# A change to a kernel

A Trainium2 kernel in Tile. Each change is traced through the code before it is run; then its result is given, and at the end why.

## The inputs

From the reference program:

~~~python
kernel_name = 'mk_hybrid_d1_jaxref_r4_43a904'
~~~

The reference program's inputs, by name, type and shape:

~~~text
L0_attn_a_x: float32 [2, 1024, 512]
L0_attn_a_W_qkv: float32 [1536, 512]
L0_attn_a_b_qkv: float32 [1536]
L0_attn_a_W_out: float32 [512, 512]
L0_attn_a_b_out: float32 [512]
L0_attn_b_w_qkv: float32 [512, 1536]
L0_attn_b_b_qkv: float32 [1536]
L0_attn_b_w_proj: float32 [512, 512]
L0_attn_b_b_proj: float32 [512]
L0_ffn_w_gate: float32 [2048, 512]
L0_ffn_w_up: float32 [2048, 512]
L0_ffn_w_down: float32 [512, 2048]
~~~

## The kernel

This version passes the check below. Parts that the changes do not touch are left out, as marked.

~~~python
from contextlib import ExitStack, nullcontext
import concourse.bass as bass
import concourse.tile as tile
from concourse import bass_isa, mybir
from concourse.masks import make_identity
from concourse._compat import with_exitstack
FP = mybir.dt.float32
HP = mybir.dt.float16
BF = mybir.dt.bfloat16
I32 = mybir.dt.int32
AF = mybir.ActivationFunctionType
ALU = mybir.AluOpType
AX = mybir.AxisListType
PSUM = bass.MemoryType.PSUM
DRAM = bass.MemoryType.DRAM
NB, S, C = 2, 1024, 512
HID = 2048
TB = 512
RS = 32.0 ** -0.5
NEG = -float(2.0 ** 100)
QKV_AT = [(-2.6, 0.5), (0.5, 2.2), (2.2, 5.0), (7.0, 11.5), (12.6, 16.2), (16.8, 20.2), (20.8, 24.2), (24.8, 28.2)]
S_AT, T_AT = (-1.4, -0.6), (0.1, 1.0)
RINGS = (7, 3)
LOAD_AT = -1.98
PREP2_AT = (5.0, 11.5)
SUM_J = 1
BUFS = {"xn": 2, "x1": 6, "v": 4, "p": 2, "phl": 2, "so": 3, "tmp": 2, "hl": 2, "ot": 5, "wa": 2, "gu": 3, "wd": 3, "th": 2, "gh": 4}
PREP_AT = (-1.0, 3.8)
FFN_AT = [(4, 0.0), (8, 0.9), (12, 1.55), (16, 2.9), (20, 3.55), (24, 4.9), (28, 5.55), (32, 6.9), (36, 8.01)]
QUEUES = {"split": "sync", "stage": "sync", "w1": "sync", "x": "sync", "wq": "sync", "qkst": "sync", "vst": "sync", "qkld": "sync", "vld": "sync", "mt": "sync", "wo": "sync", "wg": "sync", "wd": "sync", "out": "sync", "c": "sync"}
MANUAL = {mybir.EngineType.PE}
HI = "ap"
P_LN, P_EVAC, P_ATT, P_ATD, P_FIN = 100, 300, 200, 0, 100
XS = 1024.0
PSC = 16384.0
@with_exitstack
def tile_two_layers(ctx, tc, x, w1, bp1, bv1, bo1, w2, bp2, bv2, bo2, wgu, wd, out):
    nc = tc.nc
    pool = lambda name, bufs, **k: ctx.enter_context(tc.tile_pool(name=name, bufs=bufs, **k))
    cst = pool("cst", 1)
    lay = pool("lay", 1)
    ring = pool("ring", 1)
    st = pool("st", 2)
    xnp = pool("xn", BUFS["xn"])
    x1p = pool("x1", BUFS["x1"])
    xtp = pool("xt", 1)
    stp = pool("stg", 1)
    vp = pool("v", BUFS["v"])
    pp = pool("p", BUFS["p"])
    phl = pool("phl", BUFS["phl"])
    sop = pool("so", 1)
    tmp = pool("tmp", BUFS["tmp"])
    hlp = pool("hl", BUFS["hl"])
    otp = pool("ot", BUFS["ot"])
    wap = pool("wa", BUFS["wa"])
    gup = pool("gu", BUFS["gu"])
    wdp = pool("wd", BUFS["wd"])
    thp = pool("th", BUFS["th"])
    ghp = pool("gh", BUFS["gh"])
    drs = pool("drs", 1, space=DRAM)
# ... lines 61 to 65 left out
    QUEUE = {k: getattr(nc, v) for k, v in QUEUES.items()}
    ident = cst.tile([128, 128], FP, tag="ident", name="ident")
    make_identity(nc, ident)
    identh = cst.tile([128, 128], HP, tag="identh", name="identh")
    nc.gpsimd.tensor_copy(identh, ident)
    maskS = cst.tile([128, 640], BF, tag="maskS", name="maskS")
# ... lines 72 to 74 left out
    sel = cst.tile([8, 4, 32], HP, tag="sel", name="sel")
    nc.vector.tensor_tensor(sel, ident[0:8, 0:4].unsqueeze(2).to_broadcast([8, 4, 32]),
                            ident[0:8, 4:8].unsqueeze(2).to_broadcast([8, 4, 32]), ALU.add)
    psc = cst.tile([2, TB], HP, tag="psc", name="psc")
    nc.gpsimd.memset(psc, PSC)
    mhalf = cst.tile([128, 1], FP, tag="mhalf", name="mhalf")
    nc.gpsimd.memset(mhalf, -0.5)
    half = cst.tile([128, 1], FP, tag="half", name="half")
    nc.gpsimd.memset(half, 0.5)
    NK, NQ = RINGS
    kst = [ring.tile([128, 4, TB], HP, tag=f"k{i}", name=f"k{i}") for i in range(NK)]
    qst = [ring.tile([128, 4, TB], HP, tag=f"q{i}", name=f"q{i}") for i in range(NQ)]
    ws1 = drs.tile([8, 128, 2, 2, 512], HP, tag="ws1", name="ws1")
    ws2 = drs.tile([8, 128, 2, 2, 512], HP, tag="ws2", name="ws2")
    wsg = drs.tile([16, 128, 2, 2, 512], HP, tag="wsg", name="wsg")
    wsd = drs.tile([8, 128, 2, 2, 512], HP, tag="wsd", name="wsd")
    xmid = drs.tile([NB * S, C], FP, tag="xmid", name="xmid")
    def pow2(f, inv, a):
        n = a.shape[-1]
        t = st.tile([128, 4], FP, tag="p2", name="p2", bufs=2)
        nc.vector.tensor_scalar(t[:, :n], a, 1e-30, None, ALU.max)
        nc.vector.tensor_scalar(f.bitcast(I32), t[:, :n].bitcast(I32), 0x7F800000, None, ALU.bitwise_and)
        nc.vector.reciprocal(inv, f)
    def split_chunk(src, dst, sc, into=gup, tag="gu", hi="pp"):
        o = into.tile([128, 2, 2, 512], HP, tag=tag, name="wsplit")
        for sub in range(2):
            if hi[sub] == "a":
                nc.scalar.activation(o[:, sub, 0, :], src[:, sub, :], AF.Copy, scale=sc[sub])
            else:
                nc.gpsimd.tensor_scalar(o[:, sub, 0, :], src[:, sub, :], sc[sub], 0.0, ALU.mult, ALU.add)
            nc.vector.scalar_tensor_tensor(o[:, sub, 1, :], src[:, sub, :], sc[sub], o[:, sub, 0, :],
                                           ALU.mult, ALU.subtract)
        QUEUE["split"].dma_start(dst, o)
        return o
    def stage(src, c):
        t = wdp.tile([128, 2, 512], FP, tag="wd", name="wstage")
        QUEUE["stage"].dma_start(t, src[:, c * 1024:(c + 1) * 1024].rearrange("p (s n) -> p s n", s=2))
        return t
    def amax(dst, src):
        nc.vector.tensor_reduce(dst, src, AX.X, ALU.max, apply_absolute_value=True)
    def ssq(dst, src):
        j = tmp.tile([128, 512], FP, tag="t", name="sqj")
        for sub in range(2):
            nc.scalar.activation(j, src[:, sub, :], AF.Square, accum_out=dst[:, sub:sub + 1])
    def allmax(pk, n):
        ar = st.tile([128, 4], FP, tag="ar", name="ar")
        nc.gpsimd.partition_all_reduce(ar[:, 0:n], pk[:, 0:n], 128, bass_isa.ReduceOp.max)
        return ar
    def root(a):
        nc.gpsimd.tensor_tensor(a, a, half, ALU.pow)
    def attn_scales(am, bpt, L):
        pk = st.tile([128, 4], FP, tag="pk", name="pk")
        nc.vector.tensor_reduce(pk[:, 0:1], am[:, 0:12], AX.X, ALU.max)
        amax(pk[:, 1:2], bpt)
        ar = allmax(pk, 2)
        root(ar[:, 0:1])
        nc.vector.scalar_tensor_tensor(ar[:, 1:2], ar[:, 0:1], 512.0, ar[:, 1:2], ALU.mult, ALU.add)
        f = lay.tile([128, 2], FP, tag=f"f{L}", name=f"f{L}")
        inv = lay.tile([128, 2], FP, tag=f"inv{L}", name=f"inv{L}")
        pow2(f, inv, ar[:, 0:2])
        sc = lay.tile([128, 12], FP, tag=f"sc{L}", name=f"sc{L}")
# ... lines 136 to 145 left out
        bt = lay.tile([128, 8], FP, tag=f"bt{L}", name=f"bt{L}")
# ... lines 147 to 155 left out
    def out_scales(am, r, L):
        pk = st.tile([128, 4], FP, tag="pk", name="pko")
        nc.vector.tensor_reduce(pk[:, 0:1], am, AX.X, ALU.max)
        ar = allmax(pk, 1)
        root(ar[:, 0:1])
        f = lay.tile([128, 2], FP, tag=f"fo{L}", name=f"fo{L}")
        pow2(f[:, 0:1], f[:, 1:2], ar[:, 0:1])
        nc.vector.tensor_scalar(r["swo"], f[:, 1:2], 2.0 ** 13, None, ALU.mult)
        nc.vector.tensor_scalar(r["co"], r["fb"], f[:, 0:1], 2.0 ** -24, ALU.mult, ALU.mult)
    def load_bp(L):
        t = lay.tile([128, 12], FP, tag=f"bp{L}", name=f"bp{L}")
        nc.sync.dma_start(t, bp2 if L else bp1)
        return t
    def load_bv(L):
        r = rr[L]
        r["bv"] = lay.tile([128, 512], FP, tag="bv", name=f"bv{L}")
        nc.sync.dma_start(r["bv"], (bv2 if L else bv1).to_broadcast([128, 512]))
        nc.vector.tensor_scalar(r["bv"], r["bv"], r["s"], None, ALU.mult)
    def load_bo(L):
        rr[L]["bo"] = lay.tile([128, 512], FP, tag="bo", name=f"bo{L}")
        nc.sync.dma_start(rr[L]["bo"], (bo2 if L else bo1).to_broadcast([128, 512]))
    def view(t):
        return t.rearrange("p s n -> p (s n)").rearrange("p (s n) -> p s n", s=2)
    def load_attn1():
        bpt = load_bp(0)
        hold = []
        for c in range(8):
            if c < 4:
                t = vp.tile([128, 2, 512], FP, tag="v", name="w1v")
            else:
                t = pp.tile([128, 2, 512], FP, tag="pf", name="w1p") if c < 6 else \
                    wdp.tile([128, 2, 512], FP, tag="wd", name="w1d")
            QUEUE["w1"].dma_start(t, w1[:, c * 1024:(c + 1) * 1024].rearrange("p (s n) -> p s n", s=2))
            hold.append(t)
        return hold, bpt
    def scale_attn1(hold, bpt):
        am = lay.tile([128, 16], FP, tag="am", name="am1")
        for c in range(6):
            ssq(am[:, 2 * c:2 * c + 2], hold[c])
        r = attn_scales(am[:, 0:12], bpt, 0)
        for c in range(6, 8):
            ssq(am[:, 2 * c:2 * c + 2], hold[c])
        out_scales(am[:, 12:16], r, 0)
        r["ws"] = ws1
        return r
    def prep_attn2_units():
        u = []
        am = lay.tile([128, 16], FP, tag="am", name="am2")
        for c in range(8):
            u.append(lambda c=c: ssq(am[:, 2 * c:2 * c + 2], stage(w2, c)))
        def scales():
            r = attn_scales(am[:, 0:12], load_bp(1), 1)
            out_scales(am[:, 12:16], r, 1)
            r["ws"] = ws2
            rr[1] = r
        def split(c):
            k = rr[1]["swo"] if c >= 6 else rr[1]["sw"]
            split_chunk(stage(w2, c), ws2[c], (k, k))
        u.append(scales)
        for c in range(8):
            u.append(lambda c=c: split(c))
        return u
    def prep_ffn_units(rf):
        u = []
        for q in range(4):
            z = {}
            am = lay.tile([128, 2, 4], FP, tag=f"amf{q % 2}", name=f"amf{q}")
            amd = lay.tile([128, 4], FP, tag=f"amd{q % 2}", name=f"amd{q}")
            sc = lay.tile([128, 5], FP, tag=f"scf{q}", name=f"scf{q}")
            fd = lay.tile([128, 2], FP, tag=f"fd{q}", name=f"fd{q}")
            rf[q] = {"ct": sc[:, 3:4], "cd": sc[:, 4:5]}
            def load(q=q, z=z):
                t = stp.tile([128, 2, 2, 512], FP, tag="stg", name="wst2")
                z["t"] = [t[:, 0], t[:, 1]]
                for c in range(4):
                    src = wgu[:, (4 * q + c) * 1024:(4 * q + c + 1) * 1024].rearrange("p (s n) -> p s n", s=2)
                    if c < 2:
                        QUEUE["stage"].dma_start(z["t"][c], src)
                    else:
                        z["t"].append(stage(wgu, 4 * q + c))
            u.append(load)
            for c in range(4):
                u.append(lambda c=c, am=am, z=z: amax(am[:, :, c], z["t"][c]))
            def scales(am=am, sc=sc, q=q):
                pk = st.tile([128, 4], FP, tag="pk", name="pkf")
                nc.vector.tensor_reduce(pk[:, 0:2], am, AX.X, ALU.max)
                ar = allmax(pk, 2)
                f = lay.tile([128, 2], FP, tag=f"ff{q % 2}", name="ff")
                inv = lay.tile([128, 2], FP, tag=f"invf{q % 2}", name="invf")
                pow2(f, inv, ar[:, 0:2])
                nc.vector.tensor_scalar(sc[:, 0:2], inv, 2.0 ** 13, None, ALU.mult)
                nc.vector.tensor_scalar(sc[:, 3:4], f[:, 0:1], 2.0 ** -24, None, ALU.mult)
                nc.vector.tensor_scalar(sc[:, 4:5], f[:, 0:1], f[:, 1:2], 2.0 ** -8, ALU.mult, ALU.mult)
            u.append(scales)
            for c in range(4):
                u.append(lambda c=c, z=z, sc=sc, q=q: split_chunk(z["t"][c], wsg[4 * q + c], (sc[:, 0:1], sc[:, 1:2]),
                                                                  hi=HI))
            def down1(z=z, amd=amd, q=q):
                z["d"] = [stage(wd, 2 * q + c) for c in range(2)]
                for c in range(2):
                    ssq(amd[:, 2 * c:2 * c + 2], z["d"][c])
            def down2(z=z, amd=amd, sc=sc, fd=fd):
                pk = st.tile([128, 4], FP, tag="pk", name="pkd")
                nc.vector.tensor_reduce(pk[:, 0:1], amd, AX.X, ALU.max)
                ar = allmax(pk, 1)
                root(ar[:, 0:1])
                pow2(fd[:, 0:1], fd[:, 1:2], ar[:, 0:1])
                nc.vector.tensor_scalar(sc[:, 2:3], fd[:, 1:2], 2.0 ** 13, None, ALU.mult)
                nc.vector.tensor_scalar(sc[:, 4:5], sc[:, 4:5], fd[:, 0:1], None, ALU.mult)
            u += [down1, down2]
            for c in range(2):
                u.append(lambda c=c, z=z, sc=sc, q=q: split_chunk(z["d"][c], wsd[2 * q + c], (sc[:, 2:3], sc[:, 2:3]),
                                                                  hi=HI))
        return u
    def ahead(offset):
        return tc.high_priority(offset) if offset else nullcontext()
    def three(ps, lhs, rhs, n):
        m = 3 * n
        i = 0
        for k in range(n):
            if k:
                yield
            for a, b in ((0, 0), (0, 1), (1, 0)):
                nc.tensor.matmul(ps, lhsT=lhs(k, a), rhs=rhs(k, b), start=(i == 0), stop=(i == m - 1))
                i += 1
    def steps_of(w, n, f):
        it = []
        def step():
            if not it:
                it.append(f())
            next(it[0], None)
        return [(w / n, step)] * n
    def norm(src):
        with ahead(P_LN):
            s6 = st.tile([128, 6], FP, tag="s6", name="s6", bufs=3)
            nc.vector.bn_stats(s6, src)
            mv = st.tile([128, 2], FP, tag="mv", name="mv", bufs=3)
            nc.vector.bn_aggr(mv, s6)
            a = st.tile([128, 2], FP, tag="lna", name="lna", bufs=3)
            nc.vector.tensor_scalar(a[:, 0:1], mv[:, 0:1], -1.0, None, ALU.mult)
            nc.vector.tensor_scalar(a[:, 1:2], mv[:, 1:2], 1e-5, None, ALU.add)
            rs = st.tile([128, 1], FP, tag="lnr", name="lnr", bufs=3)
            nc.gpsimd.tensor_tensor(rs, a[:, 1:2], mhalf, ALU.pow)
            xn = xnp.tile([128, 512], FP, tag="xn", name="xn")
            nc.gpsimd.tensor_scalar(xn, src, a[:, 0:1], rs, ALU.add, ALU.mult)
        return xn
    def turn(xn, xT, tt):
        with ahead(P_LN):
            ps = psS.tile([128, 4, 128], FP, tag="s", name="psx")
            for k in range(4):
                nc.tensor.transpose(ps[:, k, :], xn[:, k * 128:(k + 1) * 128], ident)
            cols = slice(tt * 128, (tt + 1) * 128)
            nc.scalar.activation(xT[:, :, 0, cols], ps, AF.Copy, scale=XS)
            nc.vector.scalar_tensor_tensor(xT[:, :, 1, cols], ps, XS, xT[:, :, 0, cols], ALU.mult, ALU.subtract)
    steps = [(L, b, k) for L in range(2) for b in range(NB) for k in range(2)]
    K, Q, V, O, QD, VD = {}, {}, {}, {}, {}, {}
    def row0(n):
        L, b, k = steps[n]
        return b * S + k * TB
    def load_x(n, tt, into, tag):
        src = x if steps[n][0] == 0 else xmid
        xt = into.tile([128, 512], FP, tag=tag, name="xin")
        QUEUE["x"].dma_start(xt, src[row0(n) + tt * 128: row0(n) + (tt + 1) * 128, :])
        return xt
    def split(dst, t):
        nc.gpsimd.tensor_scalar(dst[:, 0, :], t, 1.0, 0.0, ALU.mult, ALU.add)
        nc.gpsimd.tensor_tensor(dst[:, 1, :], t, dst[:, 0, :], ALU.subtract)
    def qkv(n, given=None):
        u = []
        z = {}
        def ln(tt):
            z["xn", tt] = norm(given["x"][tt] if given else load_x(n, tt, xnp, "xin"))
        def lnt(tt):
            if tt == 0:
                z["xT"] = xtp.tile([128, 4, 2, TB], HP, tag="xtq", name=f"xtq{n}")
            turn(z["xn", tt], z["xT"], tt)
        def weights(c):
            if given:
                return given["w"](c)
            t = wap.tile([128, 2, 2, 512], HP, tag="wa", name="wqkv")
            QUEUE["wq"].dma_start(t, rr[steps[n][0]]["ws"][c])
            return t
        def qk(g, which):
            r = rr[steps[n][0]]
            if which == 0:
                z["w", g] = weights(g)
            xT, w = z["xT"], z["w", g]
            ps = psD.tile([128, 512], FP, tag="d", name="psqk")
            yield from three(ps, lambda k, a: w[:, which, a, k * 128:(k + 1) * 128],
                  lambda k, a: xT[:, k, a, :], 4)
            t = tmp.tile([128, 512], FP, tag="t", name="qkt")
            with ahead(P_EVAC):
                nc.scalar.activation(t, ps, AF.Identity, scale=r["cq" if which == 0 else "ck"],
                                     bias=r["bias"][:, 2 * g + which:2 * g + which + 1])
            hl = hlp.tile([128, 2, 512], HP, tag="hl", name="hl")
            split(hl, t)
            d = drr.tile([4, 2, 32, 512], HP, tag="qd", name="qd")
            QUEUE["qkst"].dma_start(d[:, 0, :, :], hl[:, 0, :])
            QUEUE["qkst"].dma_start(d[:, 1, :, :], hl[:, 1, :])
            QD[n, g, which] = d
        def v(tt):
            r = rr[steps[n][0]]
            if tt == 0:
                if steps[n][1:] == (0, 0):
                    load_bv(steps[n][0])
                z["wv"] = [weights(4), weights(5)]
                VD[n] = drr.tile([128, 4, 2, 512], HP, tag="vd", name="vd", bufs=4)
            xT, wv = z["xT"], z["wv"]
            ps = psD.tile([128, 512], FP, tag="d", name="psv")
            yield from three(ps, lambda k, a: xT[:, k, a, tt * 128:(tt + 1) * 128],
                  lambda k, a: wv[k // 2][:, k % 2, a, :], 4)
            t = tmp.tile([128, 512], FP, tag="t", name="vt")
            with ahead(P_EVAC):
                nc.vector.scalar_tensor_tensor(t, ps, r["ck"], r["bv"], ALU.mult, ALU.add)
            hl = hlp.tile([128, 2, 512], HP, tag="hl", name="hlv")
            split(hl, t)
            QUEUE["vst"].dma_start(VD[n][:, tt], hl)
        a = [(0.25, lambda tt=tt: ln(tt)) for tt in range(4)]
        b = [(0.25, lambda tt=tt: lnt(tt)) for tt in range(4)]
        u += [a[0], a[1], b[0], a[2], b[1], a[3], b[2], b[3]]
        for g in range(4):
            for w in range(2):
                u += steps_of(1, 4, lambda g=g, w=w: qk(g, w))
            if g == 1:
                for tt in range(4):
                    u += steps_of(1, 4, lambda tt=tt: v(tt))
        return u
    def load_qk(n, g):
        for which in range(2):
            d = QD.pop((n, g, which))
            both = d.rearrange("h r d n -> (r d) h n")
            hi = d[:, 0, :, :].rearrange("h d n -> d h n")
            if which == 0:
                q = qst[(4 * n + g) % NQ]
                Q[n, g] = q
                QUEUE["qkld"].dma_start(q[0:64, :, :], both)
                QUEUE["qkld"].dma_start(q[64:96, :, :], hi)
            else:
                kk = kst[(4 * n + g) % NK]
                K[n, g] = kk
                QUEUE["qkld"].dma_start(kk[0:32, :, :], hi)
                QUEUE["qkld"].dma_start(kk[32:96, :, :], both)
    def load_v(n, i):
        if i == 0:
            V[n] = []
        t = vp.tile([128, 4, 2, 256], HP, tag="v", name=f"v{n}_{i}")
        QUEUE["vld"].dma_start(t, VD[n][:, :, :, i * 256:(i + 1) * 256])
        V[n].append(t)
    ST = {}
    def s_unit(n, g, i, p):
        L, b, blk = steps[n]
        r, nk = rr[L], blk + 1
        if (n, g) not in ST:
            ST[n, g] = [st.tile([128, 4, 4, 2], FP, tag="bst", name="bst"),
                        st.tile([128, 4, 4, 2], FP, tag="sst", name="sst")]
        bst, sst = ST[n, g]
        q = Q[n, g]
        kk = K[n - nk + 1 + p, g]
        diag = p == nk - 1
        w = (i + 1) * 128 if diag else 512
        msk = maskS[:, 640 - w:640] if diag else maskS[:, 0:512]
        for h in range(4):
            if h:
                yield
            ps = psS.tile([128, 512], FP, tag="s", name="pss")
            with ahead(P_ATT):
                nc.tensor.matmul(ps[:, :w], lhsT=q[0:96, h, i * 128:(i + 1) * 128],
                                 rhs=kk[0:96, h, 0:w], start=True, stop=True)
            so = sop.tile([128, 512], FP, tag="so", name="so", bufs=BUFS["so"])
            bb = bst[:, i, h, p:p + 1]
            with ahead(P_ATD):
                nc.vector.tensor_tensor_reduce(out=so[:, :w], in0=ps[:, :w], in1=msk, op0=ALU.add,
                                               op1=ALU.min, scale=r["nal"], scalar=3.0e38, accum_out=bb)
                nc.scalar.activation(so[:, :w], so[:, :w], AF.Exp, scale=-1.0, bias=bb,
                                     accum_out=sst[:, i, h, p:p + 1])
    def s_fin(n, g):
        L, b, blk = steps[n]
        r, nk = rr[L], blk + 1
        bst, sst = ST[n, g]
        q = Q[n, g]
        m = st.tile([128, 4, 2, 4], HP, tag="mr", name="mr")
        m1, m2 = m[:, :, 0, :], m[:, :, 1, :]
        with ahead(P_FIN):
            if nk == 2:
                bm = st.tile([128, 4, 4], FP, tag="bm", name="bm")
                nc.vector.tensor_tensor(bm, bst[:, :, :, 0], bst[:, :, :, 1], ALU.min)
            else:
                bm = bst[:, :, :, 0]
            nc.vector.tensor_scalar(m1, bm, r["cm"], None, ALU.mult)
            nc.vector.scalar_tensor_tensor(m2, bm, r["cm"], m1, ALU.mult, ALU.subtract)
        yield
        with ahead(P_FIN):
            mt = rows(m, "mt")
            for t in range(2):
                QUEUE["mt"].dma_start(q[96 + t:97 + t, :, :], mt[4 * t:4 * t + 4, :])
        ST[n, g] = (bst, sst, m1, m2)
    def rows(m, tag):
        pm = psT.tile([8, 4, 128], HP, tag="s", name="pm")
        for i in range(4):
            nc.tensor.transpose(pm[:, i, :], m[:, i].rearrange("p t h -> p (t h)"), identh)
        mt = st.tile([8, TB], HP, tag=tag, name="mt", bufs=2 if tag == "mt" else 1)
        nc.scalar.copy(mt, pm.rearrange("p a b -> p (a b)"))
        return mt
    def s_sum(n, g):
# ... lines 460 to 462 left out
        bh = st.tile([128, 4, 4], FP, tag="bh", name="bh")
        nc.vector.tensor_tensor(bh, m1, m2, ALU.add)
        dl = st.tile([128, nk, 4, 4], FP, tag=f"dl{nk}", name="dl")
# ... lines 466 to 468 left out
        sm = st.tile([128, 4, 4], FP, tag="sm", name="sm")
# ... lines 470 to 474 left out
        ri = st.tile([128, 4, 2, 4], HP, tag="ri", name="ri")
# ... lines 476 to 480 left out
        prb = psT.tile([128, 512], FP, tag="s", name="prb")
        nc.tensor.matmul(prb, lhsT=sel.rearrange("p a b -> p (a b)"), rhs=rt, start=True, stop=True)
        rb = tmp.tile([128, 512], FP, tag="rb", name="rb", bufs=1)
        nc.scalar.activation(rb, prb, AF.Copy, scale=2.0 ** -28)
        ST[n, g] = rb
    PA, PH, LAST = {}, {}, {}
    def geo(n, j):
        dj = j - 4 * steps[n][2]
        q0 = dj * 128 if dj > 0 else 0
        return dj, q0, 512 - q0
    def t_unit(n, g, j):
# ... lines 492 to 496 left out
        hl = phl.tile([128, 2, 4, 512], HP, tag="phl", name="phl")
        PH[n, g, j] = hl
        for hp in range(2):
            pf = pp.tile([128, 2, 512], FP, tag="pf", name="pf")
            for h2 in range(2):
# ... lines 502 to 504 left out
                pt = psT.tile([128, 512], FP, tag="s", name="pst")
# ... lines 506 to 517 left out
    def av_unit(n, g, j):
        blk = steps[n][2]
        nj = 4 * (blk + 1)
        if j == 0:
            PA[n, g] = psA.tile([128, 512], FP, tag="a", name="pa")
        pa = PA[n, g]
        dj, q0, w = geo(n, j)
        hl = PH.pop((n, g, j))
# ... lines 526 to 535 left out
    def av_end(n, g):
        of = tmp.tile([128, 512], FP, tag="t", name="of")
        nc.vector.tensor_tensor(of, PA.pop((n, g)), ST.pop((n, g)), ALU.mult)
        o = otp.tile([128, 2, 512], HP, tag="o", name=f"o{n}_{g}")
        nc.gpsimd.tensor_scalar(o[:, 0, :], of, 1.0, 0.0, ALU.mult, ALU.add)
        LAST[n] = nc.gpsimd.tensor_tensor(o[:, 1, :], of, o[:, 0, :], ALU.subtract)
        O[n, g] = o
    def s_stream(k):
        n, g = k // 4, k % 4
        nk = steps[n][2] + 1
        u = []
        for i in range(4):
            for p in range(nk):
                u += steps_of(4, 4, lambda i=i, p=p: s_unit(n, g, i, p))
        return u + steps_of(2, 2, lambda: s_fin(n, g))
    def t_stream(k):
        n, g = k // 4, k % 4
        nj = 4 * (steps[n][2] + 1)
        u = []
        extra = steps_of(1, 3, lambda: s_sum(n, g))
        for j in range(nj + 1):
            t = steps_of(4, 4, lambda j=j: t_unit(n, g, j)) if j < nj else []
            v = steps_of(2, 3, lambda j=j: av_unit(n, g, j - 1)) if j else []
            u += t + v
            if extra and j >= SUM_J:
                u += [extra.pop(0)] if j < nj - 1 else extra
                if j >= nj - 1:
                    extra = []
        u.append((0.1, lambda: av_end(n, g)))
        return u
    def ffn(n, rf):
        L, b, k = steps[n]
        src = x if L == 0 else xmid
        dst = out if L == 1 else xmid
        z = {"x1": [], "wo": [], "gh": [], "wd": []}
        u = []
        def proj(tt):
# ... lines 573 to 575 left out
            if tt == 0:
                z["xT"] = xtp.tile([128, 4, 2, TB], HP, tag="xtf", name=f"xtf{n}")
                for i in range(2):
                    t = gup.tile([128, 2, 2, 512], HP, tag="gu", name="wo")
                    QUEUE["wo"].dma_start(t, r["ws"][6 + i])
                    z["wo"].append(t)
            wo = z["wo"]
            xr = x1p.tile([128, 512], FP, tag="x1", name="x1")
            QUEUE["x"].dma_start(xr, src[row0(n) + tt * 128: row0(n) + (tt + 1) * 128, :])
            with tc.issue_after(LAST[n].ins):
                nc.gpsimd.tensor_tensor(xr, xr, r["bo"], ALU.add)
            ps = psD.tile([128, 512], FP, tag="d", name="pso")
            yield from three(ps, lambda k, a: O[n, k][:, a, tt * 128:(tt + 1) * 128],
                  lambda k, a: wo[k // 2][:, k % 2, a, :], 4)
            with ahead(P_EVAC):
                nc.vector.scalar_tensor_tensor(xr, ps, r["co"], xr, ALU.mult, ALU.add)
            z["x1"].append(xr)
            z["xn", tt] = norm(xr)
        def gate_up(qt, c):
            xT = z["xT"]
            w = gup.tile([128, 2, 2, 512], HP, tag="gu", name="wgut")
            QUEUE["wg"].dma_start(w, wsg[4 * qt + c])
            pg = psD.tile([128, 512], FP, tag="d", name="pg")
            yield from three(pg, lambda k, a: w[:, 0, a, k * 128:(k + 1) * 128], lambda k, a: xT[:, k, a, :], 4)
            th = thp.tile([128, 512], FP, tag="th", name="th")
            with ahead(P_EVAC):
                nc.scalar.activation(th, pg, AF.Tanh, scale=rf[qt]["ct"])
                nc.vector.scalar_tensor_tensor(th, th, 1.0, pg, ALU.add, ALU.mult)
            yield
            pu = psD.tile([128, 512], FP, tag="d", name="pu")
            yield from three(pu, lambda k, a: w[:, 1, a, k * 128:(k + 1) * 128], lambda k, a: xT[:, k, a, :], 4)
            with ahead(P_EVAC):
                nc.vector.scalar_tensor_tensor(th, th, 2.0 ** -52, pu, ALU.mult, ALU.mult)
            hl = ghp.tile([128, 2, 512], HP, tag="gh", name="gh")
            nc.gpsimd.tensor_scalar(hl[:, 0, :], th, 1.0, 0.0, ALU.mult, ALU.add)
            nc.vector.tensor_tensor(hl[:, 1, :], th, hl[:, 0, :], ALU.subtract)
            z["gh"].append(hl)
        def down(qt, tt):
            if tt == 0:
                z["wds"] = []
                for i in range(2):
                    t = wdp.tile([128, 2, 2, 512], HP, tag="wd", name="wdt")
                    QUEUE["wd"].dma_start(t, wsd[2 * qt + i])
                    z["wds"].append(t)
            gh, wds, x1 = z["gh"][4 * qt:4 * qt + 4], z["wds"], z["x1"][tt]
            ps = psD.tile([128, 512], FP, tag="d", name="psd")
            yield from three(ps, lambda k, a: gh[k][:, a, tt * 128:(tt + 1) * 128],
                  lambda k, a: wds[k // 2][:, k % 2, a, :], 4)
            with ahead(P_EVAC):
                nc.vector.scalar_tensor_tensor(x1, ps, rf[qt]["cd"], x1, ALU.mult, ALU.add)
            if qt == 3:
                QUEUE["out"].dma_start(dst[row0(n) + tt * 128: row0(n) + (tt + 1) * 128, :], x1)
        for tt in range(4):
            u.append(steps_of(1, 4, lambda tt=tt: proj(tt)))
        for tt in range(4):
            u.append([(0.25, lambda tt=tt: turn(z["xn", tt], z["xT"], tt))])
        for qt in range(4):
            for c in range(4):
                u.append(steps_of(2, 8, lambda qt=qt, c=c: gate_up(qt, c)))
            for tt in range(4):
                u.append(steps_of(1, 4, lambda qt=qt, tt=tt: down(qt, tt)))
        return u
    xs0 = [load_x(0, tt, x1p, "x1") for tt in range(4)]
    hold, bpt1 = load_attn1()
    for kk in kst:
        QUEUE["c"].dma_start(kk[96:98, :, :], psc.unsqueeze(1).to_broadcast([2, 4, TB]))
    rr = [None, None]
    N = len(steps)
    NS = 4 * N
    rf = {}
    def split1(c):
        k = rr[0]["swo"] if c >= 6 else rr[0]["sw"]
        return split_chunk(hold[c], ws1[c], (k, k), wap, "wa", hi="aa")
    line = []
    def put(lo, hi, u, rank):
        tot = sum(w for w, _ in u)
        a = 0
        for w, f in u:
            line.append((lo + (hi - lo) * (a + 0.5 * w) / tot, rank, len(line), f))
            a += w
    def one(u):
        return [(1, f) for f in u]
    def scale1():
        rr[0] = scale_attn1(hold, bpt1)
    for n in range(N):
        u = qkv(n, {"x": xs0, "w": split1} if n == 0 else None)
        lo, hi = QKV_AT[n]
        if n == 0:
            put(-3.0, -2.9, u[:8], 0)
            put(-2.8, -2.7, one([scale1]), 0)
            u = u[8:]
        put(lo, hi, u, 2)
        ends = [t for t, _, _, _ in line[-len(u):]][-48:][3::4]
        for g in range(4):
            done = ends[2 * g + 1 if g < 2 else 2 * g + 5]
            t = max(4 * n + g + LOAD_AT, done + 0.01)
            put(t, t, one([lambda n=n, g=g: load_qk(n, g)]), 3)
        for i in range(2):
            t = max(4 * n - 0.9 + i, ends[7] + 0.01)
            put(t, t, one([lambda n=n, i=i: load_v(n, i)]), 3)
    for k in range(NS):
        n, g = k // 4, k % 4
        put(k + S_AT[0], k + S_AT[1], s_stream(k), 0)
        put(k + T_AT[0], k + T_AT[1], t_stream(k), 1)
    put(-0.3, -0.1, one([lambda: split1(6), lambda: split1(7)]), 2)
    put(*PREP_AT, one(prep_ffn_units(rf)), 4)
    put(*PREP2_AT, one(prep_attn2_units()), 4)
    fq = []
    for n in range(N):
        u = ffn(n, rf)
        p, t, rest = u[0:4], u[4:8], u[8:]
        d = [fq.pop() for _ in range(4)][::-1] if n else []
        head = p[0:2] + [t[0], p[2], t[1], p[3], t[2], t[3]]
        if d:
            head = [p[0], d[0], p[1], d[1], t[0], p[2], d[2], t[1], p[3], d[3], t[2], t[3]]
        fq += head + rest
    fq = [e for u in fq for e in u]
    ftot = sum(w for w, _ in fq) / N
    done = 0.0
    for w, f in fq:
        i = 0
        while done / ftot >= FFN_AT[i + 1][1]:
            i += 1
        (t0, f0), (t1, f1) = FFN_AT[i:i + 2]
        t = t0 + (t1 - t0) * (done / ftot - f0) / (f1 - f0)
        put(t + 0.01, t + 0.01, [(1, f)], 2)
        done += w
    with tc.manual_schedule(engines=MANUAL) if MANUAL else nullcontext():
        for _, _, _, f in sorted(line, key=lambda t: t[:3]):
            f()
_INS = ["x", "w1", "bp1", "bv1", "bo1", "w2", "bp2", "bv2", "bo2", "wgu", "wd"]
def _attn_layout(wt, b, wo):
    import numpy as np
    t = wt.reshape(4, 128, 3, 4, 128)
    qk = t[:, :, 0:2].transpose(1, 3, 2, 0, 4).reshape(128, 4096)
    v = t[:, :, 2].transpose(1, 0, 2, 3).reshape(128, 2048)
    o = wo.reshape(4, 128, 512).transpose(1, 0, 2).reshape(128, 2048)
    w = np.ascontiguousarray(np.concatenate([qk, v, o], axis=1))
    b3 = b.reshape(3, 4, 128)
    bp = np.concatenate([b3[0:2].transpose(2, 1, 0).reshape(128, 8), b3[2].transpose(1, 0)], axis=1)
    return w, np.ascontiguousarray(bp), np.ascontiguousarray(b[1024:].reshape(1, 512))
def kernel(**inputs):
    import numpy as np
# ... lines 719 to 723 left out
    gu = np.stack([a["L0_ffn_w_gate"], a["L0_ffn_w_up"]]).reshape(2, 16, 128, 4, 128)
    wgu = np.ascontiguousarray(gu.transpose(4, 1, 0, 3, 2).reshape(128, 16 * 1024))
    wd = np.ascontiguousarray(a["L0_ffn_w_down"].T.reshape(16, 128, 512).transpose(1, 0, 2).reshape(128, 8192))
# ... lines 727 to 735 left out
    args = [nc.dram_tensor(n, arrays[n].shape, mybir.dt.from_np(arrays[n].dtype), kind="ExternalInput").ap()
            for n in _INS]
    o = nc.dram_tensor("out", (NB * S, C), FP, kind="ExternalOutput").ap()
# ... lines 739 to 743 left out
~~~

## The check

Each version is built for the chip and then run in the instruction-level simulator with its race detector on. The run must end, and the outputs must be finite and agree with the reference within bounds. A version can fail by a data race, a semaphore race, a deadlock, NaN or inf, wrong values, a read of memory that it has not written, or a refusal by the build. The simulator fills memory that was never written with NaN and refuses most reads of bytes that still belong to an earlier tile. Tile gives a tile its slot at its first write; tiles of one tag take their slots in the order in which the code first writes them, while other ready work may be reordered; a deadlock over slots is found when the kernel is built.

## Change 1, to the kernel above

~~~diff
--- before.py
+++ after.py
@@ -18,14 +18,16 @@
 TB = 512
 RS = 32.0 ** -0.5
 NEG = -float(2.0 ** 100)
-QKV_AT = [(-2.6, 0.5), (0.5, 2.2), (2.2, 5.0), (7.0, 11.5), (12.6, 16.2), (16.8, 20.2), (20.8, 24.2), (24.8, 28.2)]
+QKV_AT = [(-2.5, 1.3), (2, 2), (2.2, 5.0), (7.0, 11.5), (12.6, 16.2), (16.8, 20.2), (20.8, 24.2), (24.8, 28.2)]
 S_AT, T_AT = (-1.4, -0.6), (0.1, 1.0)
 RINGS = (7, 3)
 LOAD_AT = -1.98
-PREP2_AT = (5.0, 11.5)
+PREP2_AT = (8.2, 13.5)
 SUM_J = 1
-BUFS = {"xn": 2, "x1": 6, "v": 4, "p": 2, "phl": 2, "so": 3, "tmp": 2, "hl": 2, "ot": 5, "wa": 2, "gu": 3, "wd": 3, "th": 2, "gh": 4}
-PREP_AT = (-1.0, 3.8)
+FIN_D, LN_W = 0.08, 0.4
+HEAD = "p0 d0 p1 d1 p2 t0 d2 p3 t1 d3 t2 t3"
+BUFS = {"xq": 2, "xf": 2, "x1": 6, "v": 4, "p": 2, "phl": 2, "so": 3, "tmp": 2, "hl": 2, "ot": 5, "wa": 2, "gu": 3, "wd": 3, "th": 2, "gh": 4}
+PREP_AT = (0.0, 3.0)
 FFN_AT = [(4, 0.0), (8, 0.9), (12, 1.55), (16, 2.9), (20, 3.55), (24, 4.9), (28, 5.55), (32, 6.9), (36, 8.01)]
 QUEUES = {"split": "sync", "stage": "sync", "w1": "sync", "x": "sync", "wq": "sync", "qkst": "sync", "vst": "sync", "qkld": "sync", "vld": "sync", "mt": "sync", "wo": "sync", "wg": "sync", "wd": "sync", "out": "sync", "c": "sync"}
 MANUAL = {mybir.EngineType.PE}
@@ -41,7 +43,8 @@
     lay = pool("lay", 1)
     ring = pool("ring", 1)
     st = pool("st", 2)
-    xnp = pool("xn", BUFS["xn"])
+    xqp = pool("xq", BUFS["xq"])
+    xfp = pool("xf", BUFS["xf"])
     x1p = pool("x1", BUFS["x1"])
     xtp = pool("xt", 1)
     stp = pool("stg", 1)
@@ -215,58 +218,56 @@
         for c in range(8):
             u.append(lambda c=c: split(c))
         return u
-    def prep_ffn_units(rf):
-        u = []
-        for q in range(4):
-            z = {}
-            am = lay.tile([128, 2, 4], FP, tag=f"amf{q % 2}", name=f"amf{q}")
-            amd = lay.tile([128, 4], FP, tag=f"amd{q % 2}", name=f"amd{q}")
-            sc = lay.tile([128, 5], FP, tag=f"scf{q}", name=f"scf{q}")
-            fd = lay.tile([128, 2], FP, tag=f"fd{q}", name=f"fd{q}")
-            rf[q] = {"ct": sc[:, 3:4], "cd": sc[:, 4:5]}
-            def load(q=q, z=z):
-                t = stp.tile([128, 2, 2, 512], FP, tag="stg", name="wst2")
-                z["t"] = [t[:, 0], t[:, 1]]
-                for c in range(4):
-                    src = wgu[:, (4 * q + c) * 1024:(4 * q + c + 1) * 1024].rearrange("p (s n) -> p s n", s=2)
-                    if c < 2:
-                        QUEUE["stage"].dma_start(z["t"][c], src)
-                    else:
-                        z["t"].append(stage(wgu, 4 * q + c))
-            u.append(load)
-            for c in range(4):
-                u.append(lambda c=c, am=am, z=z: amax(am[:, :, c], z["t"][c]))
-            def scales(am=am, sc=sc, q=q):
-                pk = st.tile([128, 4], FP, tag="pk", name="pkf")
-                nc.vector.tensor_reduce(pk[:, 0:2], am, AX.X, ALU.max)
-                ar = allmax(pk, 2)
-                f = lay.tile([128, 2], FP, tag=f"ff{q % 2}", name="ff")
-                inv = lay.tile([128, 2], FP, tag=f"invf{q % 2}", name="invf")
-                pow2(f, inv, ar[:, 0:2])
-                nc.vector.tensor_scalar(sc[:, 0:2], inv, 2.0 ** 13, None, ALU.mult)
-                nc.vector.tensor_scalar(sc[:, 3:4], f[:, 0:1], 2.0 ** -24, None, ALU.mult)
-                nc.vector.tensor_scalar(sc[:, 4:5], f[:, 0:1], f[:, 1:2], 2.0 ** -8, ALU.mult, ALU.mult)
-            u.append(scales)
-            for c in range(4):
-                u.append(lambda c=c, z=z, sc=sc, q=q: split_chunk(z["t"][c], wsg[4 * q + c], (sc[:, 0:1], sc[:, 1:2]),
-                                                                  hi=HI))
-            def down1(z=z, amd=amd, q=q):
-                z["d"] = [stage(wd, 2 * q + c) for c in range(2)]
-                for c in range(2):
-                    ssq(amd[:, 2 * c:2 * c + 2], z["d"][c])
-            def down2(z=z, amd=amd, sc=sc, fd=fd):
-                pk = st.tile([128, 4], FP, tag="pk", name="pkd")
-                nc.vector.tensor_reduce(pk[:, 0:1], amd, AX.X, ALU.max)
-                ar = allmax(pk, 1)
-                root(ar[:, 0:1])
-                pow2(fd[:, 0:1], fd[:, 1:2], ar[:, 0:1])
-                nc.vector.tensor_scalar(sc[:, 2:3], fd[:, 1:2], 2.0 ** 13, None, ALU.mult)
-                nc.vector.tensor_scalar(sc[:, 4:5], sc[:, 4:5], fd[:, 0:1], None, ALU.mult)
-            u += [down1, down2]
-            for c in range(2):
-                u.append(lambda c=c, z=z, sc=sc, q=q: split_chunk(z["d"][c], wsd[2 * q + c], (sc[:, 2:3], sc[:, 2:3]),
-                                                                  hi=HI))
-        return u
+    class Prep:
+        def __init__(self, q):
+            self.q = q
+            self.am = lay.tile([128, 2, 4], FP, tag=f"amf{q % 2}", name=f"amf{q}")
+            self.amd = lay.tile([128, 4], FP, tag=f"amd{q % 2}", name=f"amd{q}")
+            self.sc = lay.tile([128, 5], FP, tag=f"scf{q}", name=f"scf{q}")
+            self.fd = lay.tile([128, 2], FP, tag=f"fd{q}", name=f"fd{q}")
+            self.t, self.d, self.w = [], [], []
+            rf[q] = {"ct": self.sc[:, 3:4], "cd": self.sc[:, 4:5]}
+        def load(self, c):
+            if c < 2:
+                if c == 0:
+                    self.st = stp.tile([128, 2, 2, 512], FP, tag="stg", name="wst2")
+                self.t.append(self.st[:, c])
+                src = wgu[:, (4 * self.q + c) * 1024:(4 * self.q + c + 1) * 1024]
+                QUEUE["stage"].dma_start(self.t[c], src.rearrange("p (s n) -> p s n", s=2))
+            else:
+                self.t.append(stage(wgu, 4 * self.q + c))
+        def loadd(self, i):
+            self.d.append(stage(wd, 2 * self.q + i))
+        def amax(self, c):
+            amax(self.am[:, :, c], self.t[c])
+        def scales(self):
+            q, sc = self.q, self.sc
+            pk = st.tile([128, 4], FP, tag="pk", name="pkf")
+            nc.vector.tensor_reduce(pk[:, 0:2], self.am, AX.X, ALU.max)
+            ar = allmax(pk, 2)
+            f = lay.tile([128, 2], FP, tag=f"ff{q % 2}", name="ff")
+            inv = lay.tile([128, 2], FP, tag=f"invf{q % 2}", name="invf")
+            pow2(f, inv, ar[:, 0:2])
+            nc.vector.tensor_scalar(sc[:, 0:2], inv, 2.0 ** 13, None, ALU.mult)
+            nc.vector.tensor_scalar(sc[:, 3:4], f[:, 0:1], 2.0 ** -24, None, ALU.mult)
+            nc.vector.tensor_scalar(sc[:, 4:5], f[:, 0:1], f[:, 1:2], 2.0 ** -8, ALU.mult, ALU.mult)
+        def split(self, c):
+            sc = self.sc
+            self.w.append(split_chunk(self.t[c], wsg[4 * self.q + c], (sc[:, 0:1], sc[:, 1:2]), hi=HI))
+        def sum(self, i):
+            ssq(self.amd[:, 2 * i:2 * i + 2], self.d[i])
+        def scaled(self):
+            sc, fd = self.sc, self.fd
+            pk = st.tile([128, 4], FP, tag="pk", name="pkd")
+            nc.vector.tensor_reduce(pk[:, 0:1], self.amd, AX.X, ALU.max)
+            ar = allmax(pk, 1)
+            root(ar[:, 0:1])
+            pow2(fd[:, 0:1], fd[:, 1:2], ar[:, 0:1])
+            nc.vector.tensor_scalar(sc[:, 2:3], fd[:, 1:2], 2.0 ** 13, None, ALU.mult)
+            nc.vector.tensor_scalar(sc[:, 4:5], sc[:, 4:5], fd[:, 0:1], None, ALU.mult)
+        def splitd(self, i):
+            k = self.sc[:, 2:3]
+            self.w.append(split_chunk(self.d[i], wsd[2 * self.q + i], (k, k), hi=HI))
     def ahead(offset):
         return tc.high_priority(offset) if offset else nullcontext()
     def three(ps, lhs, rhs, n):
@@ -285,7 +286,7 @@
                 it.append(f())
             next(it[0], None)
         return [(w / n, step)] * n
-    def norm(src):
+    def norm(src, xn):
         with ahead(P_LN):
             s6 = st.tile([128, 6], FP, tag="s6", name="s6", bufs=3)
             nc.vector.bn_stats(s6, src)
@@ -296,7 +297,6 @@
             nc.vector.tensor_scalar(a[:, 1:2], mv[:, 1:2], 1e-5, None, ALU.add)
             rs = st.tile([128, 1], FP, tag="lnr", name="lnr", bufs=3)
             nc.gpsimd.tensor_tensor(rs, a[:, 1:2], mhalf, ALU.pow)
-            xn = xnp.tile([128, 512], FP, tag="xn", name="xn")
             nc.gpsimd.tensor_scalar(xn, src, a[:, 0:1], rs, ALU.add, ALU.mult)
         return xn
     def turn(xn, xT, tt):
@@ -320,18 +320,21 @@
     def split(dst, t):
         nc.gpsimd.tensor_scalar(dst[:, 0, :], t, 1.0, 0.0, ALU.mult, ALU.add)
         nc.gpsimd.tensor_tensor(dst[:, 1, :], t, dst[:, 0, :], ALU.subtract)
+    WQ = {}
     def qkv(n, given=None):
-        u = []
         z = {}
         def ln(tt):
-            z["xn", tt] = norm(given["x"][tt] if given else load_x(n, tt, xnp, "xin"))
+            xt = given["x"][tt] if n == 0 else load_x(n, tt, xqp, "xq")
+            z["xn", tt] = norm(xt, xt)
         def lnt(tt):
             if tt == 0:
-                z["xT"] = xtp.tile([128, 4, 2, TB], HP, tag="xtq", name=f"xtq{n}")
+                z["xT"] = xtp.tile([128, 4, 2, TB], HP, tag="xtf" if n == 1 else "xtq", name=f"xtq{n}")
             turn(z["xn", tt], z["xT"], tt)
         def weights(c):
-            if given:
-                return given["w"](c)
+            if n < 2:
+                if n == 0:
+                    WQ[c] = given["w"](c)
+                return WQ[c]
             t = wap.tile([128, 2, 2, 512], HP, tag="wa", name="wqkv")
             QUEUE["wq"].dma_start(t, rr[steps[n][0]]["ws"][c])
             return t
@@ -372,14 +375,9 @@
             QUEUE["vst"].dma_start(VD[n][:, tt], hl)
         a = [(0.25, lambda tt=tt: ln(tt)) for tt in range(4)]
         b = [(0.25, lambda tt=tt: lnt(tt)) for tt in range(4)]
-        u += [a[0], a[1], b[0], a[2], b[1], a[3], b[2], b[3]]
-        for g in range(4):
-            for w in range(2):
-                u += steps_of(1, 4, lambda g=g, w=w: qk(g, w))
-            if g == 1:
-                for tt in range(4):
-                    u += steps_of(1, 4, lambda tt=tt: v(tt))
-        return u
+        qks = [[steps_of(1, 4, lambda g=g, w=w: qk(g, w)) for w in range(2)] for g in range(4)]
+        vs = [steps_of(1, 4, lambda tt=tt: v(tt)) for tt in range(4)]
+        return [a[0], a[1], b[0], a[2], b[1], a[3], b[2], b[3]], qks, vs
     def load_qk(n, g):
         for which in range(2):
             d = QD.pop((n, g, which))
@@ -547,7 +545,7 @@
         for i in range(4):
             for p in range(nk):
                 u += steps_of(4, 4, lambda i=i, p=p: s_unit(n, g, i, p))
-        return u + steps_of(2, 2, lambda: s_fin(n, g))
+        return u
     def t_stream(k):
         n, g = k // 4, k % 4
         nj = 4 * (steps[n][2] + 1)
@@ -590,11 +588,14 @@
             with ahead(P_EVAC):
                 nc.vector.scalar_tensor_tensor(xr, ps, r["co"], xr, ALU.mult, ALU.add)
             z["x1"].append(xr)
-            z["xn", tt] = norm(xr)
+            z["xn", tt] = norm(xr, xfp.tile([128, 512], FP, tag="xf", name="xn"))
         def gate_up(qt, c):
             xT = z["xT"]
-            w = gup.tile([128, 2, 2, 512], HP, tag="gu", name="wgut")
-            QUEUE["wg"].dma_start(w, wsg[4 * qt + c])
+            if n == 0:
+                w = prep[qt].w[c]
+            else:
+                w = gup.tile([128, 2, 2, 512], HP, tag="gu", name="wgut")
+                QUEUE["wg"].dma_start(w, wsg[4 * qt + c])
             pg = psD.tile([128, 512], FP, tag="d", name="pg")
             yield from three(pg, lambda k, a: w[:, 0, a, k * 128:(k + 1) * 128], lambda k, a: xT[:, k, a, :], 4)
             th = thp.tile([128, 512], FP, tag="th", name="th")
@@ -612,8 +613,8 @@
             z["gh"].append(hl)
         def down(qt, tt):
             if tt == 0:
-                z["wds"] = []
-                for i in range(2):
+                z["wds"] = prep[qt].w[4:6] if n == 0 else []
+                for i in range(2 if n else 0):
                     t = wdp.tile([128, 2, 2, 512], HP, tag="wd", name="wdt")
                     QUEUE["wd"].dma_start(t, wsd[2 * qt + i])
                     z["wds"].append(t)
@@ -630,10 +631,23 @@
         for tt in range(4):
             u.append([(0.25, lambda tt=tt: turn(z["xn", tt], z["xT"], tt))])
         for qt in range(4):
+            pre = [[] for _ in range(5)]
+            if n == 0:
+                p = prep[qt]
+                pre[0] = [lambda p=p: p.split(1), lambda p=p: p.split(2)]
+                pre[1] = [lambda p=p: p.split(3), lambda p=p: p.loadd(1), lambda p=p: p.sum(0), lambda p=p: p.sum(1)]
+                pre[2] = [p.scaled, lambda p=p: p.splitd(0)]
+                pre[3] = [lambda p=p: p.splitd(1)]
+                if qt < 3:
+                    o = prep[qt + 1]
+                    pre[2] += [lambda o=o, c=c: o.load(c) for c in range(3)]
+                    pre[3] += [lambda o=o: o.load(3), lambda o=o: o.loadd(0)]
+                    pre[3] += [lambda o=o, c=c: o.amax(c) for c in range(4)]
+                    pre[4] = [o.scales, lambda o=o: o.split(0)]
             for c in range(4):
-                u.append(steps_of(2, 8, lambda qt=qt, c=c: gate_up(qt, c)))
+                u.append([(0, f) for f in pre[c]] + steps_of(2, 8, lambda qt=qt, c=c: gate_up(qt, c)))
             for tt in range(4):
-                u.append(steps_of(1, 4, lambda qt=qt, tt=tt: down(qt, tt)))
+                u.append([(0, f) for f in pre[4] if tt == 0] + steps_of(1, 4, lambda qt=qt, tt=tt: down(qt, tt)))
         return u
     xs0 = [load_x(0, tt, x1p, "x1") for tt in range(4)]
     hold, bpt1 = load_attn1()
@@ -645,7 +659,8 @@
     rf = {}
     def split1(c):
         k = rr[0]["swo"] if c >= 6 else rr[0]["sw"]
-        return split_chunk(hold[c], ws1[c], (k, k), wap, "wa", hi="aa")
+        ring = (gup, "gu") if c in (4, 5) else (wap, "wa")
+        return split_chunk(hold[c], ws1[c], (k, k), *ring, hi="aa")
     line = []
     def put(lo, hi, u, rank):
         tot = sum(w for w, _ in u)
@@ -657,37 +672,46 @@
         return [(1, f) for f in u]
     def scale1():
         rr[0] = scale_attn1(hold, bpt1)
+    parts = [qkv(n, {"x": xs0, "w": split1} if n == 0 else None) for n in range(N)]
+    put(-3.0, -2.9, parts[0][0], 0)
+    put(-2.8, -2.7, one([scale1]), 0)
+    put(-2.69, -2.6, parts[1][0], 0)
+    last = {}
     for n in range(N):
-        u = qkv(n, {"x": xs0, "w": split1} if n == 0 else None)
+        if n == 1:
+            continue
         lo, hi = QKV_AT[n]
-        if n == 0:
-            put(-3.0, -2.9, u[:8], 0)
-            put(-2.8, -2.7, one([scale1]), 0)
-            u = u[8:]
+        if n:
+            put(lo - LN_W, lo, parts[n][0], 0)
+        u = []
+        ms = (0, 1) if n == 0 else (n,)
+        for g in range(4):
+            for m in ms:
+                u += parts[m][1][g][0] + parts[m][1][g][1]
+                last[m, g] = parts[m][1][g][1][-1][1]
+            if g == 1:
+                for m in ms:
+                    u += [e for v in parts[m][2] for e in v]
+                    last[m, "v"] = parts[m][2][3][-1][1]
         put(lo, hi, u, 2)
-        ends = [t for t, _, _, _ in line[-len(u):]][-48:][3::4]
-        for g in range(4):
-            done = ends[2 * g + 1 if g < 2 else 2 * g + 5]
-            t = max(4 * n + g + LOAD_AT, done + 0.01)
-            put(t, t, one([lambda n=n, g=g: load_qk(n, g)]), 3)
-        for i in range(2):
-            t = max(4 * n - 0.9 + i, ends[7] + 0.01)
-            put(t, t, one([lambda n=n, i=i: load_v(n, i)]), 3)
     for k in range(NS):
         n, g = k // 4, k % 4
         put(k + S_AT[0], k + S_AT[1], s_stream(k), 0)
+        (_, f), _ = steps_of(2, 2, lambda n=n, g=g: s_fin(n, g))
+        put(k + S_AT[1], k + S_AT[1], one([f]), 0)
+        put(k + S_AT[1] + FIN_D, k + S_AT[1] + FIN_D, one([f]), 0)
         put(k + T_AT[0], k + T_AT[1], t_stream(k), 1)
     put(-0.3, -0.1, one([lambda: split1(6), lambda: split1(7)]), 2)
-    put(*PREP_AT, one(prep_ffn_units(rf)), 4)
+    prep = [Prep(q) for q in range(4)]
+    put(*PREP_AT, one([lambda c=c: prep[0].load(c) for c in range(4)] + [lambda: prep[0].loadd(0)]
+                      + [lambda c=c: prep[0].amax(c) for c in range(4)] + [prep[0].scales, lambda: prep[0].split(0)]), 4)
     put(*PREP2_AT, one(prep_attn2_units()), 4)
     fq = []
     for n in range(N):
         u = ffn(n, rf)
         p, t, rest = u[0:4], u[4:8], u[8:]
         d = [fq.pop() for _ in range(4)][::-1] if n else []
-        head = p[0:2] + [t[0], p[2], t[1], p[3], t[2], t[3]]
-        if d:
-            head = [p[0], d[0], p[1], d[1], t[0], p[2], d[2], t[1], p[3], d[3], t[2], t[3]]
+        head = [{"p": p, "t": t, "d": d}[e[0]][int(e[1])] for e in HEAD.split() if d or e[0] != "d"]
         fq += head + rest
     fq = [e for u in fq for e in u]
     ftot = sum(w for w, _ in fq) / N
@@ -700,6 +724,36 @@
         t = t0 + (t1 - t0) * (done / ftot - f0) / (f1 - f0)
         put(t + 0.01, t + 0.01, [(1, f)], 2)
         done += w
+    groups = []
+    for e in sorted((e for e in line if e[1] == 2), key=lambda t: t[:3]):
+        if groups and groups[-1][-1][3] is e[3]:
+            groups[-1].append(e)
+        else:
+            same = [q for q in groups[-40:] if q[0][3] is e[3]]
+            if same:
+                same[0].append(e)
+            else:
+                groups.append([e])
+    line = [e for e in line if e[1] != 2]
+    ends = {}
+    starts = [q[0][0] for q in groups if len(q) > 1]
+    m = 0
+    for q in groups:
+        t0 = q[0][0]
+        t1 = t0
+        if len(q) > 1:
+            m += 1
+            t1 = starts[m] if m < len(starts) else t0 + 0.1
+        for i, e in enumerate(q):
+            line.append((t0 + (t1 - t0) * i / len(q), 2, len(line), e[3]))
+        ends[q[0][3]] = line[-1][0]
+    for n in range(N):
+        for g in range(4):
+            t = max(4 * n + g + LOAD_AT, ends[last[n, g]] + 0.005)
+            put(t, t, one([lambda n=n, g=g: load_qk(n, g)]), 3)
+        for i in range(2):
+            t = max(4 * n - 0.9 + i, ends[last[n, "v"]] + 0.005)
+            put(t, t, one([lambda n=n, i=i: load_v(n, i)]), 3)
     with tc.manual_schedule(engines=MANUAL) if MANUAL else nullcontext():
         for _, _, _, f in sorted(line, key=lambda t: t[:3]):
             f()
~~~

### Trace

1. The hunks, in order:
 - Constants: `QKV_AT[0]` becomes (-2.5, 1.3) and `QKV_AT[1]` goes unused. `PREP2_AT` and `PREP_AT` move. `FIN_D`, `LN_W` and `HEAD` are new. In `BUFS`, "xn" is replaced by "xq" and "xf", 2 each; "gu" stays 3 and "wd" stays 3.
 - Pools: `xnp` becomes `xqp` and `xfp`.
 - `prep_ffn_units` becomes class `Prep`, which keeps split tiles in `self.w`.
 - `norm(src, xn)` writes into a caller's tile.
 - `qkv`: block 1 shares block 0's weights through `WQ`, and its xT goes under tag "xtf". It returns parts instead of one list.
 - `s_stream` drops `s_fin`, which is placed separately.
 - `ffn`: for n == 0, `gate_up` and `down` read `prep[qt].w`, and `pre` lists carry the preparation.
 - `split1`: chunks 4 and 5 go to tag "gu".
 - Main program: qkv of blocks 0 and 1 are interleaved, heads follow `HEAD`, rank-2 entries are regrouped, and the loads are placed from `ends`.

2. Space. The old pool "xn" held tags "xin" and "xn", 2 slots each of 128x512 fp32 (2 KiB per partition), 8 KiB in all. The new "xq" and "xf" hold 2 + 2 slots, also 8 KiB. No growth shows.

3. Names in `Prep`. Does `def amax(self, c): amax(self.am[:, :, c], ...)` call itself? Class scope is not searched from inside a method, so the name is the outer `amax`, and `rf` resolves the same way. `prep` is read inside closures of `ffn`, and `prep = [Prep(q) for q in range(4)]` runs before `ffn(n, rf)`. `w` is filled in the order split 0, 1, 2, 3, splitd 0, 1, so `w[4:6]` is the pair of down chunks.

4. In-place norm. `norm(xt, xt)` makes `nc.gpsimd.tensor_scalar(xn, src, ...)` read and write one tile elementwise at the same addresses. `bn_stats` reads it earlier, and Tile orders that read before the write. The four "xq" tiles of block 1 pass 2 slots in the order a0 a1 b0 a2 b1 a3 b2 b3; a2 needs b0's transposes, which come first. It closes.

5. Tag "xtf", one slot. Block 1's xT uses it from about -2.65 until its last qk, near 2. `ffn(0)` first writes its own at t0 of the head, after 4.0. Blocks 2 and up use "xtq", first held by block 0. Both closed by time order.

6. Tag "wa", 2 slots. Block 0 and 1 units weigh 24 over 3.8: g0 is units 0-4, g1 4-8, v 8-16, g2 from 16, at -2.5 + 3.8*16/24 = 0.03. Writes run chunk 0, 1, 6, 7 (at -0.25 and -0.15), 2, 3. Chunk 6 takes chunk 0's slot after `qk(0, 1)` of block 1, earlier on PE. Chunk 2 takes chunk 6's slot after its store DMA. No cycle.

7. Tag "wd", 3 slots. Prep 0 holds load 2, load 3 and loadd 0. `loadd(1)` in `pre[1]` follows `split(2)` of `pre[0]`, which frees load 2's slot. For the next quarter, load 2 takes load 3's slot (split 3 done in `pre[1]`), load 3 takes loadd 0's slot after `splitd(0)`, and loadd 0 takes loadd 1's after `splitd(1)`. It closes.

8. Tag "gu", 3 slots, start. First writes: chunk 4, chunk 5 (at v), `prep[0].split(0)` near 2.9, then wo0 and wo1 in `proj` tt 0 of block 0 near 4.01. The wo tiles take the slots of chunks 4 and 5, whose last reader is block 1's v(3), long past. `split(1)` and `split(2)` in `pre[0]` take the wo slots after p3 of block 0, ahead of gate_up on PE. `split(3)` takes split 0's slot after `gate_up(0, 0)`.

9. Tag "gu", middle trip. `splitd(0)` in `pre[2]` takes split 1's slot after `gate_up(qt, 1)`; `splitd(1)` takes split 2's after `gate_up(qt, 2)`; the next quarter's `split(0)` in `pre[4]` takes split 3's after `gate_up(qt, 3)`. The four downs then run, and the next `split(1)` and `split(2)` take the splitd slots. Quarters 0, 1 and 2 therefore flow.

10. Tag "gu", last trip, qt = 3 of block 0. After `pre[3]` the slots hold split 3, splitd 0 and splitd 1; `if qt < 3` adds nothing more. The downs read them: `z["wds"] = prep[qt].w[4:6] if n == 0 else []`, with `rhs` `wds[k // 2]` for k = 0..3. Before the change down's weights lay under "wd". Now both lie in "gu", because `split_chunk` defaults to `into=gup, tag="gu"` and `splitd` passes no other pool. They stay live until `down(3, 3)` of block 0.

11. What is between? For n = 1, `d = [fq.pop() for _ in range(4)][::-1]` takes those four downs, and `HEAD = "p0 d0 p1 d1 p2 t0 d2 p3 t1 d3 t2 t3"` puts p0 before d0. p0 is `proj(0)` of block 1, which writes two tiles: `t = gup.tile([128, 2, 2, 512], HP, tag="gu", name="wo")` in `for i in range(2)`. wo0 takes split 3's slot, free after `gate_up(3, 3)`. wo1 needs the slot of splitd 0 or splitd 1; each is free only after d3.

12. Does p0 need wo1? Its `rhs` is `wo[k // 2]` with n = 4, so its matmuls for k = 2 and 3 read wo1. Does PE reach d3 without p0? `MANUAL = {mybir.EngineType.PE}` with `tc.manual_schedule` keeps PE in the order of the code. p0's steps come before d0, and d3 after p3. So p0 waits for wo1, wo1 for the slot, the slot for d3, and d3 stands behind p0 on PE.

13. Could the regrouping put the downs first? Groups keep the order of their first entry, and a group's entries spread only up to the next multi-step group's start, so all of p0 precedes d0. Could a prep2 tile change the count? One ffn weighs 4 + 1 + 32 + 16 = 53; p0 of block 1 begins at 49/53 = 0.925, time about 8.15, while prep2 begins at 8.2 and its splits near 11. Extra "gu" tiles could only take slots, not free splitd 0. The cycle stands.

14. Remaining places. `s_fin` uses the same step object twice, once for each yield half; fine. Loads use `ends[last[n, g]]`, set after the last step of that group, so `QD` is filled. The slot count of "qd" is in left-out lines and is not guessed at. The left-out lines of `proj` (573 to 575) stand ahead of the printed wo loop and do not alter its tag.

15. Weighing. The cycle over "gu" at block 1's p0 needs no timing accident: four live tiles are demanded of three slots, with the release behind the waiter on one in-order engine. No earlier data fault was found, and slot deadlocks are found when the kernel is built, before any values exist. The forecast is a deadlock reported at the build.

Verdict before the run: it deadlocks (chance of passing: 4 in 100).

### Result

The version deadlocked.

~~~text
DeadlockException: Deadlock detected!
Tile x1_5960 (needed by I-5961, InstDMACopy from kernel.py::582) is waiting for a slot of tag 'x1' (without tag= or offset=, a tile's tag is its name) of pool 'x1' (bufs=6); all of that tag's slots are held by x1_2557, x1_2609, x1_2696, x1_2783, x1_5705, x1_5829.
Tile bv1_9395 (needed by I-9396, InstDMACopy from kernel.py::175) is waiting for a slot of tag 'bv' of pool 'lay' (bufs=1); all of that tag's slots are held by bv0_633.
Tile bo1_14205 (needed by I-14206, InstDMACopy from kernel.py::179) is waiting for a slot of tag 'bo' of pool 'lay' (bufs=1); all of that tag's slots are held by bo0_2550.
Tile wqkv_5922 (needed by I-5923, InstDMACopy from kernel.py::339) is waiting for a slot of tag 'wa' of pool 'wa' (bufs=2); all of that tag's slots are held by wqkv_5517, wqkv_5920.
Tile wstage_6306 (needed by I-6307, InstDMACopy from kernel.py::114) is waiting for a slot of tag 'wd' of pool 'wd' (bufs=3); all of that tag's slots are held by wstage_5808, wstage_5978, wstage_6152.
Tile wo_5703 (needed by I-5704, InstDMACopy from kernel.py::578) is waiting for a slot of tag 'gu' of pool 'gu' (bufs=3); all of that tag's slots are held by wo_5701, wsplit_5475, wsplit_5602.
If the tiles on a line above must be live at the same time, raise bufs= for their tag or give some of them another tag.
  line 793, in kernel: with tile.TileContext(nc, schedule_with_timeline_sim=True) as tc:
~~~

## Trying a fix

Steps 10 to 12 found this cycle. The line `Tile wo_5703` is wo1 of block 1's p0; its `gu` (bufs=3) holders are wo_5701, that is wo0, and wsplit_5475 and wsplit_5602, the two down chunks held until d3. A repair must supply d3 before p0 on PE for this block.

~~~diff
--- before.py
+++ after.py
@@ -712,5 +712,6 @@
         p, t, rest = u[0:4], u[4:8], u[8:]
         d = [fq.pop() for _ in range(4)][::-1] if n else []
-        head = [{"p": p, "t": t, "d": d}[e[0]][int(e[1])] for e in HEAD.split() if d or e[0] != "d"]
+        order = sorted(HEAD.split(), key=lambda e: e[0] != "d") if n == 1 else HEAD.split()
+        head = [{"p": p, "t": t, "d": d}[e[0]][int(e[1])] for e in order if d or e[0] != "d"]
         fq += head + rest
     fq = [e for u in fq for e in u]
~~~

For n == 1 the stable sort gives d0 to d3 first, then the p and t entries in their old order. The down chunks are freed before wo1 is needed, and no tile is added. Later blocks keep `HEAD`, since their down weights lie in "wd". Block 1's projections still end near 9.2, before O[2, 1] needs a fifth-plus slot near 10. The risk is a later fault that this deadlock hid, such as prep2 in "wd" and "gu". Chance of passing: 82 in 100.

The patched version passed the check.

The run confirms that the order d0 to d3, then p0, removes the cycle, and no second fault showed; the patched version was not run on a chip. It cures the fault and gives up the interleaving of downs and projections at block 1. "A repair must supply d3 before p0" is too strong: a fourth "gu" slot would also break this cycle. "A fifth-plus slot": O[2, 0] takes the fifth of "ot", and O[2, 1] needs a freed one.

## Why change 1 failed

The rule that decides is the one the check states: tiles of one tag are first written in code order, and each takes its slot at that write. A slot must therefore be released by work that does not stand, on an engine kept in code order, behind the waiter or behind a reader of the tile that waits: here d3 stands behind p0, which reads wo1. Before the change the same order of p0 before d0 was safe, because `wdt` lay under "wd" and the gate_up weights in "gu" had been consumed by then.

On a chip. The build stops while the instructions are being ordered, so no program exists and nothing reaches a chip.

The trace in hindsight. Steps 10 to 12 decided it and hold. Step 12 took the PE order from the name `manual_schedule`; the run of the patched version, which differs only in the order of block 1's head units, fits the reading. Step 14 left the "qd" slots open, and the passing run settles them for this check. It also settles the in-place norm and the shared "xtf", for the build and the simulator.

To carry over. When a change keeps prepared tiles alive as operands under an existing tag, count that tag's live tiles where two blocks' work is interleaved. Check that neither a waiter for a slot nor a reader of the waiting tile stands ahead, on an engine kept in code order, of the reader that frees the slot.
